# A change to a kernel

A Trainium2 kernel in raw Bass. Each change is traced through the code before it is run; then its result is given, and at the end why.

## The inputs

From the reference program:

~~~python
kernel_name = 'mk_seq_postln_d2_jaxref_r8_f1b02a'
~~~

The reference program's inputs, by name, type and shape:

~~~text
L0_attn_x: float32 [4, 1024, 128]
L0_attn_mask: int32 [4, 256]
L0_attn_Wq: float32 [128, 128]
L0_attn_bq: float32 [128]
L0_attn_Wk: float32 [128, 128]
L0_attn_bk: float32 [128]
L0_attn_Wv: float32 [128, 128]
L0_attn_bv: float32 [128]
L0_attn_Wo: float32 [128, 128]
L0_attn_bo: float32 [128]
L0_ffn_Wq: float32 [128, 2560]
L0_ffn_Wkv: float32 [128, 5120]
L0_ffn_Ws: float32 [128, 40]
L0_ffn_Wd: float32 [128, 40]
L0_ffn_Wo: float32 [64, 640]
L1_attn_Wq: float32 [128, 128]
L1_attn_bq: float32 [128]
L1_attn_Wk: float32 [128, 128]
L1_attn_bk: float32 [128]
L1_attn_Wv: float32 [128, 128]
L1_attn_bv: float32 [128]
L1_attn_Wo: float32 [128, 128]
L1_attn_bo: float32 [128]
L1_ffn_w_r: float32 [128, 1]
L1_ffn_b_r: float32 [1]
L1_ffn_W1: float32 [128, 512]
L1_ffn_b1: float32 [512]
L1_ffn_W2: float32 [512, 128]
L1_ffn_b2: float32 [128]
~~~

## The kernel

This version passes the check below. Parts that the changes do not touch are left out, as marked.

~~~python
import concourse.bass as bass
from concourse import mybir
from contextlib import ExitStack, nullcontext
F32 = mybir.dt.float32
F32R = mybir.dt.float32r
BF16 = mybir.dt.bfloat16
I32 = mybir.dt.int32
ALU = mybir.AluOpType
ACT = mybir.ActivationFunctionType
AX = mybir.AxisListType
P = 128
B, T, D = 4, 1024, 128
NT = T // P
HALF = 512
LN_EPS = 1e-5
H = 16
HD = D // H
ONE = 1
class Steps:
    def __init__(self, eng, sem, base=0):
        self.eng, self.sem, self.base, self.n = eng, sem, base, 0
    def done(self, ins):
        ins.then_inc(self.sem, 1)
        self.n += 1
        return ins
    def settle(self):
        self.eng.wait_ge(self.sem, self.base + self.n)
    def settle_apart(self):
        self.settle()
        self.eng.sem_inc(self.sem, 1)
        self.n += 1
    def link(self, ins):
        self.done(ins)
        self.settle()
def layer_norm_parts(nc, st, y, out, stats, mv, rs, tmp):
    for half in range(2):
# ... lines 37 to 54 left out
    for half in range(2):
# ... lines 56 to 64 left out
LN_STEPS = 3 * NT + 3 + 9
# ... lines 66 to 68 left out
    def names(self, tag):
        def sem(name):
            self.handles.append(self.held.enter_context(self.nc.semaphore(tag + name)))
            return self.handles[-1]
        return sem
    def clear(self, eng):
        numbers = sorted(handle.num for handle in self.handles)
        first = 0
# ... lines 77 to 113 left out
class ExpertFront:
    NH, E, DH, TOP = 8, 5, 64, 3
    NG = 2 * NH
# ... lines 117 to 122 left out
    def __init__(self, nc, ctx, signals, I, tag):
        NH, E, NG = self.NH, self.E, self.NG
        self.nc, self.I, self.tag = nc, I, tag
        held = lambda name, shape: ctx.enter_context(nc.sbuf_tensor(tag + name, shape, F32))
        self.picked, self.xT = held("picked", [P, 2, NT, NH * E]), held("xT", [P, T])
        self.base = self.end = nc.sbuf_base
        sb, sem = self.place, signals.names(tag)
# ... lines 130 to 142 left out
    def place(self, name, shape, dt=F32):
        tensor = self.nc.alloc_sbuf_tensor_at(self.tag + name, shape, dt, offset=self.end)
        size = 2 if dt == BF16 else 4
        for n in shape[1:]:
            size *= n
        self.end += -(-size // 32) * 32
        return tensor.ap()
    def load_gates(self, sp):
        at = self.NH * self.E
# ... lines 152 to 202 left out
    def later_gate_parts(self, dve, b):
        nc, gate, beats, mask = self.nc, self.gate, self.beats, self.mask
        NH, E, NG, DH = self.NH, self.E, self.NG, self.DH
        st = Steps(dve, self.steps, self.steps_of(b))
# ... lines 207 to 238 left out
    def gate_parts(self, dve):
        b = 0
        nc, gate, beats, mask, picked = self.nc, self.gate, self.beats, self.mask, self.picked
        NH, E, NG, DH = self.NH, self.E, self.NG, self.DH
        st = Steps(dve, self.steps)
# ... lines 244 to 278 left out
def linear_into(nc, x_dram, out, ps, ident, I, place, signals, front):
    ctx = ExitStack()
    with ctx:
        sb = lambda name, shape, dt=F32: ctx.enter_context(nc.sbuf_tensor("a_" + name, shape, dt))
        sem = signals.names("a_")
        NG, GH, NH2 = 4, H // 4, NT // 2
# ... lines 285 to 293 left out
        xT = sb("xT", [P, 2, T])
        q, k = sb("q", [P, 2, T]), sb("k", [P, 2, T])
        apart = sb("apart", [P, 2, NH2, GH, P])
        weights = sb("weights", [P, 2, NG, HALF])
# ... lines 298 to 315 left out
        MOMENT_STEPS, NEWTON_STEPS = 2 * NT + 2, 14
# ... lines 317 to 773 left out
def switch_attention(nc, x, kept, ps, ident, I, place, signals, past, front, lead, recips, with_max, tag):
    NH, E, DH, TOP = 8, 5, 64, 3
# ... lines 776 to 779 left out
    NG = 2 * NH
# ... lines 781 to 783 left out
    with ctx:
        sb = lambda name, shape, dt=F32: ctx.enter_context(nc.sbuf_tensor(tag + name, shape, dt))
        sem = signals.names(tag)
# ... lines 787 to 791 left out
        w, wg, xh, xl, g15, picked, xT = front.w, front.wg, front.xh, front.xl, front.g15, front.picked, front.xT
# ... lines 793 to 818 left out
        xT_ps, xT_sb, gate_ps, gate_exp = map(sem, ("xT_ps", "xT_sb", "gate_ps", "gate_exp"))
        proj_ps, mult, tok_rdy, tok_side, side_step = map(sem, ("proj_ps", "mult", "tok_rdy", "tok_side", "side_step"))
# ... lines 821 to 825 left out
        share_rdy, zT_ps, zT_sb, y_rdy = map(sem, ("share_rdy", "zT_ps", "zT_sb", "y_rdy"))
        z_rdy = [sem("z_rdy0"), sem("z_rdy1")]
        norm_steps = sem("norm_steps")
# ... lines 829 to 836 left out
        SHARES = NT * E
        MOMENT_STEPS, NEWTON_STEPS = 2 * NT + 2, 14
# ... lines 839 to 846 left out
        def run_periods(eng, period):
            def batch(b, first, last):
                for h in range(NH):
                    period(b * NH + h, b, h, h % 2,
                           before=(b - 1, NH - 1) if h == 0 else (b, h - 1),
                           ahead=(h + 2) % NH,
# ... lines 853 to 915 left out
        def _(pool):
# ... lines 917 to 965 left out
            def sum_aside(n, t):
                pool.wait_ge(mult, MULT0 + U * n + 2 * t + 2)
                dst = tok[:, n % 4, :, t, :].rearrange("p j (f d) -> p f j d", f=2)
                part = gated[:, t % 2, :, :].rearrange("p f (j d e) -> p f j d e", j=3, e=E)
# ... lines 970 to 1360 left out
        def _(dve):
# ... lines 1362 to 1364 left out
            def gate_part(n, b, h, t, j):
# ... lines 1366 to 1375 left out
                shape = lambda a: a.rearrange("p (j d e) -> p j d e", j=3, e=E)
# ... lines 1377 to 1514 left out
    return ExpertTail(nc=nc, x=x, out=out, ident=ident, z=z[(B - 1) % 2], zT=zT, wo=wo, y=y, norm_tiles=(stats, mv, rs, tmp),
                      o_rdy=o_rdy, z_last=z_last, normed=normed, newton=newton, norm_steps=norm_steps,
                      counts={"o": O0 + B * NH, "z": SHARES, "normed": NT * (B - 1), "newton": NEWTON_STEPS * (B - 1)},
                      rows=[min(P, ED - c * P) for c in range(3)])
def rotary_attention(nc, x, out, ps, ident, I, place, signals, tag):
    G = 4
    NG = H // G
    STEPS = G // 2 * NT
    BS = NG * STEPS
    NP = H // 2
    Z_PIECES = [(kind, half) for half in range(2) for kind in ("turn_out", "project_out")]
    X_PIECES = ([("turn_x", 0), ("turn_x", 1)] + [(kind, half) for kinds in (("q", "q_sw"), ("k", "k_sw")) for half in range(2) for kind in kinds]
                + [("v", 0), ("v", 1)])
    NZ, NX = len(Z_PIECES), len(X_PIECES)
    TURN = 4
# ... lines 1530 to 1532 left out
    with ctx:
        sb = lambda name, shape, dt=F32: ctx.enter_context(nc.sbuf_tensor(tag + name, shape, dt))
        sem = signals.names(tag)
# ... lines 1536 to 1541 left out
        xs, xT, xb = sb("xs", [P, NT, D]), sb("xT", [P, T]), sb("xb", [P, NT, D])
        rot, part = sb("rot", [P, HALF]), sb("part", [P, HALF])
# ... lines 1544 to 1550 left out
        ao, aoT = sb("ao", [P, NT, D]), sb("aoT", [P, T])
        y = sb("y", [P, NT, D])
        stats, mv, rs, tmp = sb("stats", [P, NT, 6]), sb("mv", [P, NT, 2]), sb("rs", [P, NT]), sb("tmp", [P, 2, NT])
        recips, ok, good, total = sb("recips", [P, B * H * NT]), sb("ok", [P, B * H * NT]), sb("good", [P, 1]), sb("total", [1, 1])
        judged = sem("judged")
# ... lines 1556 to 1559 left out
        x_in, filled, used, rope_steps = map(sem, ("x_in", "filled", "used", "rope_steps"))
        xb_rdy, vg_rdy, laid_out, laid_first = map(sem, ("xb_rdy", "vg_rdy", "laid_out", "laid_first"))
        staged = [sem("staged0"), sem("staged1")]
        score_ps, exp_rdy, pv_done, acc_sb, accT_ps, recip_rdy, ao_rdy, norm_steps = map(sem, ("score_ps", "exp", "pv", "acc_sb", "accT_ps", "recip_rdy", "ao_rdy", "norm_steps"))
# ... lines 1564 to 1568 left out
        NORM_STEPS = LN_STEPS + 1
# ... lines 1570 to 1572 left out
        def z_index(b, k):
            return NX + (NZ + NX) * b + k
        def x_index(xb_no, k):
            return k if isinstance(xb_no, int) and xb_no == 0 else z_index(xb_no - 1, NZ + k)
# ... lines 1577 to 1670 left out
        def _(pe):
# ... lines 1672 to 1766 left out
            pe.wait_ge(used, NX)
            pe.sem_inc(filled, NZ)
# ... lines 1769 to 1786 left out
        def _(dve):
            dve.sem_inc(acc_sb, ONE)
            dve.sem_inc(ao_rdy, ONE)
            dve.sem_inc(norm_steps, ONE)
# ... lines 1791 to 1796 left out
            def piece(index, kind, half, b):
# ... lines 1798 to 1801 left out
                if kind == "turn_x":
                    nc.vector.tensor_copy(xT[:, cols], bank).then_inc(used, 1)
                elif kind == "turn_out":
                    nc.vector.tensor_copy(aoT[:, cols], bank).then_inc(used, 1)
                elif kind == "v":
                    nc.vector.tensor_tensor(v[:, bass.ds(b * NT + 4 * half, 4), :], tiles, b_all[:, 0, :].unsqueeze(1).broadcast_to([P, 4, D]), ALU.add).then_inc(used, 1)
# ... lines 1808 to 1816 left out
                else:
                    j = ("q_sw", "k_sw").index(kind)
                    st = Steps(dve, rope_steps, ROPE_STEPS * b + 10 * j + 5 * half)
                    nc.vector.scalar_tensor_tensor(part[:, :], bank, b_col[:, 2 + j:3 + j], sin[:, cols], ALU.add, ALU.mult).then_inc(used, 1)
# ... lines 1821 to 1825 left out
            def norm(b):
                dve.wait_ge(used, z_index(b + 1, NZ) if not (isinstance(b, int) and b == B - 1) else z_index(B, NZ) - NX)
# ... lines 1828 to 1841 left out
            def normalize(b, pair):
# ... lines 1843 to 1848 left out
                for s in range(2):
                    at = pair * 2 * HD + s * HD
                    o = ao[:, :, at:at + HD].rearrange("p (f j) c -> p f j c", f=2)
                    nc.vector.tensor_tensor(o, t5[:, s, :, :, 0:HD], recip[:, s, :, :].unsqueeze(3).broadcast_to([P, 2, 4, HD]), ALU.mult).then_inc(ao_rdy, 1)
            for k, (kind, half) in enumerate(X_PIECES):
                piece(k, kind, half, 0)
            dve.wait_ge(used, NX)
            dve.sem_inc(used, NZ)
# ... lines 1857 to 1877 left out
class ExpertTail:
    PIECES = [("turn", half, c) for half in range(2) for c in range(3)]
    PIECES = PIECES[0:3] + [("project", 0, None)] + PIECES[3:6] + [("project", 1, None)]
# ... lines 1881 to 1884 left out
    def banks_left(self, pe):
        pe.wait_ge(self.o_rdy, self.counts["o"])
    def multiply(self, pe, k, bank):
        nc, (kind, half, c) = self.nc, self.PIECES[k]
        if kind == "turn":
            if c == 0:
                pe.wait_ge(self.z_last, self.counts["z"] // 2 * (half + 1))
# ... lines 1892 to 1899 left out
    def take(self, dve, k, bank):
        nc, (kind, half, c) = self.nc, self.PIECES[k]
        if kind == "turn":
            return nc.vector.tensor_copy(self.zT[0:self.rows[c], c, :], bank[0:self.rows[c], :])
        if half == 0:
            dve.wait_ge(self.normed, self.counts["normed"])
            dve.wait_ge(self.newton, self.counts["newton"])
        at = (B - 1) * NT + 4 * half
        return nc.vector.tensor_tensor(self.y[:, 4 * half:4 * half + 4, :], bank.rearrange("p (t c) -> p t c", t=4), self.x[:, at:at + 4, :], ALU.add)
    def norm(self, dve):
        st = Steps(dve, self.norm_steps)
        layer_norm(self.nc, st, self.y, self.out[:, (B - 1) * NT:B * NT, :], *self.norm_tiles)
        st.settle()
class RotaryLead:
    G = 4
    PIECES = ([("turn_x", 0), ("turn_x", 1)] + [(kind, half) for kinds in (("q", "q_sw"), ("k", "k_sw")) for half in range(2) for kind in kinds]
# ... lines 1916 to 1919 left out
    COUNTS = B * 8 * NT
    def __init__(self, nc, signals, x, ps, ident, I, tag):
        self.nc, self.x, self.I, self.ident, self.bank = nc, x, I, ident, ps[:, 0, :]
        self.base = self.end = nc.sbuf_base
        self.tag = tag
        sem, sb = signals.names(tag), self.place
# ... lines 1926 to 1928 left out
        self.spared = self.end - self.base
        self.cos, self.sin = sb("cos", [P, T]), sb("sin", [P, T])
        self.xT = sb("xT", [P, T])
        self.rot, self.part = sb("rot", [P, HALF]), sb("part", [P, HALF])
# ... lines 1933 to 1944 left out
        self.filled, self.used, self.rope_steps = map(sem, ("filled", "used", "rope_steps"))
        self.vg_rdy, self.laid_out, self.laid_first = map(sem, ("vg_rdy", "laid_out", "laid_first"))
        self.staged = [sem("staged0"), sem("staged1")]
    def place(self, name, shape, dt=F32):
        tensor = self.nc.alloc_sbuf_tensor_at(self.tag + name, shape, dt, offset=self.end)
        size = 4
        for n in shape[1:]:
            size *= n
        self.end += -(-size // 32) * 32
        return tensor.ap()
    def load(self, sp):
        sp.sem_inc(self.laid_out, ONE)
        I, b_col, b_all = self.I, self.b_col, self.b_all
        def column(dst, src, rdy):
            sp.dma_start(dst, I[src].rearrange("(p o) -> p o", o=1)).then_inc(rdy, 16)
        def all_rows(j, src):
            sp.dma_start(b_all[:, j, :], I[src].rearrange("(o n) -> o n", o=1).broadcast_to([P, D])).then_inc(self.v_in, 16)
        sp.dma_start(self.wq[:, :], I["L1_attn_Wq"]).then_inc(self.q_in, 16)
        sp.dma_start(self.wq_sw[:, :], I["L1_attn_Wq_sw"]).then_inc(self.q_in, 16)
        column(b_col[:, 0:1], "L1_attn_bq", self.q_in)
        column(b_col[:, 2:3], "L1_attn_bq_sw", self.q_in)
        sp.dma_start(self.cos[:, :], I["cos"]).then_inc(self.q_in, 16)
        sp.dma_start(self.sin[:, :], I["sin"]).then_inc(self.q_in, 16)
        sp.dma_start(self.wk[:, :], I["L1_attn_Wk"]).then_inc(self.k_in, 16)
        sp.dma_start(self.wk_sw[:, :], I["L1_attn_Wk_sw"]).then_inc(self.k_in, 16)
        column(b_col[:, 1:2], "L1_attn_bk", self.k_in)
        column(b_col[:, 3:4], "L1_attn_bk_sw", self.k_in)
        sp.dma_start(self.wv[:, :], I["L1_attn_Wv"]).then_inc(self.v_in, 16)
        sp.dma_start(self.wo[:, :], I["L1_attn_Wo"]).then_inc(self.v_in, 16)
        all_rows(0, "L1_attn_bv")
        all_rows(1, "L1_attn_bo")
    def lay_out(self, sp, b, groups, laid, js=(0, 1)):
        G = self.G
# ... lines 1978 to 1991 left out
    def multiply(self, pe, k):
        kind, half = self.PIECES[k]
        bank, xT, nc = self.bank, self.xT, self.nc
# ... lines 1995 to 1998 left out
        if kind in ("q", "q_sw", "k", "k_sw"):
# ... lines 2000 to 2009 left out
    def take(self, dve, k):
        kind, half = self.PIECES[k]
        bank, nc, cols = self.bank, self.nc, slice(half * HALF, (half + 1) * HALF)
        rot, part, split, b_col = self.rot, self.part, self.split, self.b_col
        dve.wait_ge(self.filled, k + 1)
        if kind == "turn_x":
            nc.vector.tensor_copy(self.xT[:, cols], bank).then_inc(self.used, 1)
        elif kind == "v":
            if half == 0:
                dve.wait_ge(self.v_in, 16 * 4)
            nc.vector.tensor_tensor(self.v[:, 4 * half:4 * half + 4, :], bank.rearrange("p (t c) -> p t c", t=4), self.b_all[:, 0, :].unsqueeze(1).broadcast_to([P, 4, D]), ALU.add).then_inc(self.used, 1)
        elif kind in ("q", "k"):
            j = "qk".index(kind)
            nc.vector.scalar_tensor_tensor(rot[:, :], bank, b_col[:, j:j + 1], self.cos[:, cols], ALU.add, ALU.mult).then_inc(self.used, 1)
        else:
            j = ("q_sw", "k_sw").index(kind)
            st = Steps(dve, self.rope_steps, 10 * j + 5 * half)
            nc.vector.scalar_tensor_tensor(part[:, :], bank, b_col[:, 2 + j:3 + j], self.sin[:, cols], ALU.add, ALU.mult).then_inc(self.used, 1)
# ... lines 2028 to 2032 left out
    def values(self, pool):
# ... lines 2034 to 2038 left out
        pool.wait_ge(self.clear, 2)
# ... lines 2040 to 2046 stand in the diff
    BS = NG * STEPS
# ... lines 2048 to 2060 stand in the diff
        sb = lead.place
        sem = signals.names(tag)
        wq, wk, wv, wo, wq_sw, wk_sw = lead.wq, lead.wk, lead.wv, lead.wo, lead.wq_sw, lead.wk_sw
        b_col, b_all, cos, sin, xT, rot, part = lead.b_col, lead.b_all, lead.cos, lead.sin, lead.xT, lead.rot, lead.part
        split, keys, queries, v = lead.split, lead.keys, lead.queries, lead.v
        vg, probs, acc, ao = lead.vg, lead.probs, lead.acc, lead.ao
        xb = sb("xb", [P, NT, D])
        aoT = sb("aoT", [P, T])
        y = sb("y", [P, NT, D])
        stats, mv, rs, tmp = sb("stats", [P, NT, 6]), sb("mv", [P, NT, 2]), sb("rs", [P, NT]), sb("tmp", [P, 2, NT])
        own_recips = recips[:, lead.COUNTS:]
# ... lines 2072 to 2078 stand in the diff
        score_ps, exp_rdy, pv_done, acc_sb, accT_ps, recip_rdy, ao_rdy, norm_steps = map(sem, ("score_ps", "exp", "pv", "acc_sb", "accT_ps", "recip_rdy", "ao_rdy", "norm_steps"))
        unit_b = [ps[:, WIDE * k:WIDE * (k + 1), :] for k in range(NU)]
        acc_b, piece_b = ps[:, 6, :], ps[:, 7, :]
        NORM_STEPS = LN_STEPS + 1
# ... lines 2083 to 2091 stand in the diff
                at.update({PIECE_STEPS[k]: (NX + k, "tail", k, b) for k in range(NE)})
            else:
# ... lines 2094 to 2099 stand in the diff
        def units_for(tiles):
            return -(-tiles // WIDE)
        def turned_at(b, i):
            return b * NP + (i - TURN) // NT if i >= TURN else max(b * NP - 1, 0)
        def batches(eng, body):
# ... lines 2105 to 2108 left out
        def _(sp):
            def stage(b, g):
                if b * NG + g > 1:
                    sp.wait_ge(score_ps, ONE + units_for((b * NG + g - 1) * STEPS * G))
                lead.stage(sp, b, g)
            lead.lay_out(sp, 0, (1, NG), laid_out)
            def batch(b, first, last):
                sp.wait_ge(laid_out, ONE + 16 * 8 * (b + 1))
# ... lines 2117 to 2122 stand in the diff
                stage(b, 3)
# ... lines 2124 to 2130 stand in the diff
            pool.wait_ge(clear, 3)
            nc.gpsimd.memset(vg[1][:, :, :, HD:HD + 1], 1.0).then_inc(clear, 1)
            pool.wait_ge(clear, 4)
            def residual(b):
# ... lines 2135 to 2141 stand in the diff
                        at = (g * G + hh) * HD
                        nc.gpsimd.tensor_copy(vg[g % 2][:, :, hh, 0:HD], v[:, bass.ds(b * NT, NT), at:at + HD]).then_inc(vg_rdy, 1)
# ... lines 2144 to 2147 left out
        def _(act):
            act.sem_inc(exp_rdy, ONE)
            for u in range(UNITS):
                n, slot = len(tiles_of(u)), WIDE * u % RING
                spent = tiles_of(u)[-1] - RING
                if spent >= 0:
                    act.wait_ge(pv_done, ONE + STEPS + spent // G + 1)
                act.wait_ge(score_ps, ONE + u + 1)
                nc.scalar.activation(probs[:, slot:slot + n, :], unit_b[u % NU][:, 0:n, :], ACT.Exp, scale=float(HD) ** -0.5).then_inc(exp_rdy, 1)
        @block.tensor
        def _(pe):
            pe.sem_inc(score_ps, ONE)
            pe.sem_inc(pv_done, ONE + STEPS)
            def piece(index, kind, half, b, turned=0):
                bank = piece_b
                if turned:
                    pe.wait_ge(ao_rdy, ONE + turned)
                pe.wait_ge(used, index)
                c = half * HALF
                if kind == "turn_out" and half == 0:
                    pe.wait_ge(ao_rdy, ONE + NP * (b + 1))
# ... lines 2169 to 2174 stand in the diff
                for j in range(4):
# ... lines 2176 to 2181 stand in the diff
                        last = nc.tensor.matmul(cols, xT[:, t * P:(t + 1) * P], wv[:, :], start=True, stop=True)
                    elif kind == "project_out":
                        last = nc.tensor.matmul(cols, aoT[:, t * P:(t + 1) * P], wo[:, :], start=True, stop=True)
# ... lines 2185 to 2199 left out
            def products(b, i):
                par, kt, pair = i // STEPS % 2, i % NT, i // NT
                pe.wait_ge(exp_rdy, ONE + units_for(G * (b * BS + i + 1)))
                if i % STEPS == 0:
                    pe.wait_ge(vg_rdy, ONE + G * (b * NG + i // STEPS + 1))
# ... lines 2205 to 2219 left out
            pe.wait_ge(used, NX)
# ... lines 2221 to 2242 left out
            def left():
# ... lines 2244 to 2249 left out
                pe.wait_ge(used, z_index(B, NZ) - NX)
                pe.wait_ge(judged, 5)
            return left()
        @block.vector
        def _(dve):
            dve.sem_inc(acc_sb, ONE)
            dve.sem_inc(ao_rdy, ONE)
            dve.sem_inc(norm_steps, ONE)
            def piece(index, kind, half, b):
                bank = piece_b
                dve.wait_ge(filled, index + 1)
                cols = slice(half * HALF, (half + 1) * HALF)
# ... lines 2262 to 2269 stand in the diff
                    nc.vector.tensor_tensor(v[:, bass.ds(b * NT + 4 * half, 4), :], tiles, b_all[:, 0, :].unsqueeze(1).broadcast_to([P, 4, D]), ALU.add).then_inc(used, 1)
                elif kind == "project_out":
# ... lines 2272 to 2279 left out
                else:
                    j = ("q_sw", "k_sw").index(kind)
                    st = Steps(dve, rope_steps, ROPE_STEPS * b + 10 * j + 5 * half)
                    nc.vector.scalar_tensor_tensor(part[:, :], bank, b_col[:, 2 + j:3 + j], sin[:, cols], ALU.add, ALU.mult).then_inc(used, 1)
# ... lines 2284 to 2286 left out
                    st.link(nc.vector.tensor_tensor(split[:, 2 * j + 1, cols], rot[:, :], split[:, 2 * j, cols].bitcast(F32), ALU.subtract))
                    dve.sem_inc(rope_steps, 2)
            def norm(b):
                dve.wait_ge(used, z_index(b + 1, NZ) if not (isinstance(b, int) and b == B - 1) else z_index(B, NZ) - NX)
                st = Steps(dve, norm_steps, ONE + NORM_STEPS * b)
# ... lines 2292 to 2297 stand in the diff
            def normalize(b, pair):
                n = b * NP + pair
# ... lines 2300 to 2306 left out
                nc.vector.tensor_tensor(o, sums[:, :, :, 0:HD], recip.unsqueeze(3).broadcast_to([P, 4, G, HD]), ALU.mult).then_inc(ao_rdy, 1)
            dve.wait_ge(used, NX)
            def batch(b, first, last):
                at = pieces(b, first, last)
                for i in range(BS):
# ... lines 2312 to 2314 left out
                    if i % NT == TURN and not (first and i < NT):
                        normalize(*before)
                    if i in at:
# ... lines 2318 to 2323 stand in the diff
            batches(dve, batch)
            copy_acc(B - 1, NP - 1)
            normalize(B - 1, NP - 1)
            def left():
                counted = safe_parts(nc, dve, judged, recips[:, :], ok[:, :], good)
                for k, (kind, half) in enumerate(Z_PIECES):
                    next(counted, None)
                    piece(z_index(B, k) - NX, kind, half, B - 1)
                    if k == 0:
                        yield
                raise_flag(nc, dve, judged, acc_b[0:1, 0:P], total, P * (lead.COUNTS + B * H * NT), flag[0:1, 2:3])
# ... lines 2335 to 2355 stand in the diff
    ctx = ExitStack()
    with ctx:
        sb = lambda name, shape, dt=F32: ctx.enter_context(nc.sbuf_tensor(tag + name, shape, dt))
        sem = signals.names(tag)
        w1, w2, b1, b2, wr, br = weights.w1, weights.w2, weights.b1, weights.b2, weights.wr, weights.br
        if kept_from is not None:
            sb("spared", [P, spared // 4])
        xT = sb("xT", [P, 2, T])
        w_row, w_col, ge = sb("w_row", [P, 2, T]), sb("w_col", [P, 2, NT]), sb("ge", [P, 2, T])
        count, sel, weight = sb("count", [P, NT]), sb("sel", [P, 2, NT]), sb("weight", [P, 2, NT])
        hid = sb("hid", [P, NB, T])
        shifts, kept = sb("shifts", [P, NT, D]), sb("kept", [P, 2, NT, D])
# ... lines 2368 to 2371 left out
        r_in, w1_in, w2_in, b2_in = weights.r_in, weights.w1_in, weights.w2_in, weights.b2_in
        turned, xT_sb, row_ps, row_sb, col_ps, col_sb = map(sem, ("turned", "xT_sb", "row_ps", "row_sb", "col_ps", "col_sb"))
        hid_ps, hid_sb, blk_ps = map(sem, ("hid_ps", "hid_sb", "blk_ps"))
        counts, chosen, scaled, kept_rdy, y_rdy = map(sem, ("counts", "chosen", "scaled", "kept", "y"))
        moments, newton, normed, norm_steps = map(sem, ("moments", "newton", "normed", "norm_steps"))
        out_done = [sem(f"out_done{b}") for b in range(B)]
        piece_b = [ps[:, 0, :], ps[:, 1, :]]
# ... lines 2379 to 2388 stand in the diff
                sp.dma_start(out_dram[b].rearrange("(t p) c -> p t c", p=P), yo[:, b % 2, :, :]).then_inc(out_done[b], 16)
            last = out_dram[B - 1].rearrange("(t p) c -> p t c", p=P)
            sp.wait_ge(normed, NT * B - NT // 2)
            sp.dma_start(last[:, NT // 2:, :], yo[:, (B - 1) % 2, NT // 2:, :]).then_inc(out_done[B - 1], 16)
            sp.wait_ge(norm_steps, 10 + NT // 2)
# ... lines 2394 to 2398 left out
        def _(pool):
            if past is not None:
                past.clear(pool)
# ... lines 2402 to 2412 stand in the diff
            def inverse_roots(b):
                pool.wait_ge(moments, MOMENT_STEPS * (b + 1))
                st = Steps(pool, newton, NEWTON_STEPS * b)
# ... lines 2416 to 2430 left out
        def _(act):
            nc.scalar.preload_act_table(ACT.Gelu)
            def copy_x(b):
                for half in range(2):
                    act.wait_ge(turned, 2 * b + half + 1)
                    if b >= 2 and half == 0:
                        act.wait_ge(hid_ps, NB * (b - 1))
# ... lines 2438 to 2449 stand in the diff
                act.wait_ge(hid_ps, NB * b + n + 1)
# ... lines 2451 to 2453 left out
            def finish_norm(b):
                act.wait_ge(newton, NEWTON_STEPS * (b + 1))
                if b >= 2:
                    act.wait_ge(out_done[b - 2], 16)
# ... lines 2458 to 2471 stand in the diff
                if b:
                    finish_norm(b - 1)
            act.wait_ge(norm_steps, 10)
# ... lines 2475 to 2477 left out
        @block.tensor
# ... lines 2479 to 2499 stand in the diff
            def expand(b, n):
                if NB * b + n >= 2:
# ... lines 2502 to 2507 stand in the diff
            def contract(b):
# ... lines 2509 to 2511 left out
                for half in range(2):
                    if b:
                        pe.wait_ge(y_rdy, NT * (b - 1) + NT // 2 * (half + 1))
                    for j in range(4):
                        t = 4 * half + j
                        for n in range(NB):
                            last = nc.tensor.matmul(blk_b[half][:, j * P:(j + 1) * P], hid[:, n, t * P:(t + 1) * P], w2[:, n, :], start=(n == 0), stop=(n == NB - 1))
# ... lines 2519 to 2529 stand in the diff
                    turn_x(b + 1)
                if b == 0:
                    next(left, None)
# ... lines 2533 to 2579 stand in the diff
                    dve.wait_ge(moments, MOMENT_STEPS * b)
# ... lines 2581 to 2593 left out
            def last_norm(b):
# ... lines 2595 to 2597 left out
                for _ in range(3):
                    st.link(nc.vector.tensor_tensor(half_step, rs[:, :], rs[:, :], ALU.mult))
                    st.link(nc.vector.scalar_tensor_tensor(half_step, half_step, -0.5, var, ALU.mult, ALU.mult))
                    st.link(nc.vector.scalar_tensor_tensor(rs[:, :], half_step, 1.5, rs[:, :], ALU.add, ALU.mult))
                st.link(nc.vector.scalar_tensor_tensor(shift[:, :], mv[:, :, 0], -1.0, rs[:, :], ALU.mult, ALU.mult))
                assert st.n == 10, st.n
                dve.wait_ge(out_done[b - 2], 16)
# ... lines 2605 to 2617 stand in the diff
                for half in range(2):
# ... lines 2619 to 2622 left out
def redo_all(nc, r1, kept, out_dram, ps, ident, I, pasts, flag):
    signals = Signals(nc)
    sem = signals.names("redo_")
    met, cleared, restored = sem("met"), sem("cleared"), sem("restored")
    for past in pasts:
        past.release()
    expert, rotary, depth = Programs(), Programs(), Programs()
    with nc.sbuf_tensor("redo_recips", [P, RotaryLead.COUNTS], F32) as recips:
        switch_attention(nc, r1, None, ps, ident, I, nullcontext(expert), signals, None, None, None, recips, True, "b_redo_")
    held = ExitStack()
    with held:
# ... lines 2634 to 2640 stand in the diff
        block = held.enter_context(nc.Block())
        @block.sync
        def _(sp):
            with only_if(sp, flag):
                sp.wait_ge(cleared, 1)
                sp.dma_start(r1[:, :, :], kept[:, :, :]).then_inc(restored, 16)
# ... lines 2647 to 2705 left out
def program(nc, I, out_dram):
    ctx = ExitStack()
    with ctx:
        ps = ctx.enter_context(nc.psum_tensor("banks", [P, 8, HALF], F32))
        ident = ctx.enter_context(nc.sbuf_tensor("ident", [P, P], F32))
        flag = ctx.enter_context(nc.sbuf_tensor("flag", [1, 4], I32))
        r1 = ctx.enter_context(nc.sbuf_tensor("r1", [P, B * NT, D], F32))
        kept = nc.dram_tensor("r1_kept", [P, B * NT, D], F32).ap()
        linear, middle, depth = (Signals(nc) for _ in range(3))
        with ExitStack() as held:
            recips = held.enter_context(nc.sbuf_tensor("recips", [P, RotaryLead.COUNTS + B * H * NT], F32))
            front = ExpertFront(nc, held, middle, I, "b_")
            linear_into(nc, I["L0_attn_x"], r1, ps, ident, I, nc.Block(), linear, front)
# ... lines 2719 to 2728 stand in the diff
                    expert.sync_body(sp)
                    rotary.sync_body(sp)
                    ending.sync_body(sp)
# ... lines 2732 to 2752 left out
    ident = np.eye(P, dtype=np.float32)
# ... lines 2754 to 2804 left out
~~~

## The check

Each version is built for the chip and then run in the instruction-level simulator with its race detector on. The run must end, and the outputs must be finite and agree with the reference within bounds. A version can fail by a data race, a semaphore race, a deadlock, NaN or inf, wrong values, a read of memory that it has not written, or a refusal by the build. The simulator fills memory that was never written with NaN and refuses most reads of bytes that still belong to an earlier tile.

## Change 1, to the kernel above

~~~diff
--- before.py
+++ after.py
@@ -2040,7 +2040,7 @@
         pool.wait_ge(self.used, len(self.PIECES))
         for hh in range(self.G):
             nc.gpsimd.tensor_copy(vg[:, :, hh, 0:HD], self.v[:, 0:NT, hh * HD:(hh + 1) * HD]).then_inc(self.vg_rdy, 1)
-def rotary_led(nc, x, ps, ident, place, signals, lead, tail, ahead, recips, flag, tag):
+def rotary_led(nc, x, ps, ident, place, signals, lead, tail, weights_of, recips, flag, I, tag):
     G = 4
     NG = H // G
     STEPS = G // 2 * NT
@@ -2048,13 +2048,15 @@
     NP = H // 2
     Z_PIECES = [(kind, half) for half in range(2) for kind in ("turn_out", "project_out")]
     X_PIECES = lead.PIECES
-    NZ, NX, NE = len(Z_PIECES), len(X_PIECES), len(tail.PIECES)
+    D_PIECES = [("router_turn", 0), ("router_row", 0), ("router_turn", 1), ("router_row", 1), ("router_column", 0)]
+    NZ, NX, NE, ND = len(Z_PIECES), len(X_PIECES), len(tail.PIECES), len(D_PIECES)
     TURN = 3
     NORM_AT = 14
     NU, WIDE, RING = 2, lead.WIDE, lead.RING
     TILES = B * BS * G
     UNITS = -(-TILES // WIDE)
-    PIECE_STEPS = [i for i in range(5, STEPS * NG, 2) if i % NT != TURN][:NE + NX]
+    PIECE_STEPS = [i for i in range(5, STEPS * NG, 2) if i % NT != TURN][:NZ + NX + ND]
+    RANK_AT, RANK_STEPS = 58, NT + 2
     TAIL_NORM = 30
     ctx = ExitStack()
     with ctx:
@@ -2072,7 +2074,11 @@
         ok, good, total = sb("ok", [P, lead.COUNTS + B * H * NT]), sb("good", [P, 1]), sb("total", [1, 1])
         lead.kept_from = lead.end
         out = sb("r3", [P, B * NT, D])
-        judged = sem("judged")
+        w_col, count = sb("w_col", [P, NT]), sb("count", [P, NT])
+        sel, weight = sb("sel", [P, B - 1, NT]), sb("weight", [P, B - 1, NT])
+        weights = weights_of(lead)
+        w_row, ge = aoT, y[:, :, :].rearrange("p t c -> p (t c)")
+        judged, ranked = sem("judged"), sem("ranked")
         clear, filled, used, rope_steps = lead.clear, lead.filled, lead.used, lead.rope_steps
         vg_rdy, laid_out, staged = lead.vg_rdy, lead.laid_out, lead.staged
         xb_rdy = sem("xb_rdy")
@@ -2083,9 +2089,13 @@
         ROPE_STEPS = lead.ROPE_STEPS
         DMAS = 2
         def z_index(b, k):
-            return NX + NE - NZ + (NZ + NX) * b + k
+            if b == 0:
+                return NX + NE - NZ + k
+            return NX + NE + NX + (NZ + NX + ND) * (b - 1) + k
         def x_index(b, k):
             return z_index(b - 1, NZ + k)
+        def d_index(b, k):
+            return z_index(b, NZ + (NX if b + 1 < B else 0) + k)
         def pieces(b, first, last):
             at = {}
             if first:
@@ -2094,6 +2104,8 @@
                 at.update({PIECE_STEPS[k]: (z_index(b, k), kind, half, b - 1) for k, (kind, half) in enumerate(Z_PIECES)})
             if not last:
                 at.update({PIECE_STEPS[(NE if first else NZ) + k]: (x_index(b + 1, k), kind, half, b + 1) for k, (kind, half) in enumerate(X_PIECES)})
+            if not first:
+                at.update({PIECE_STEPS[NZ + NX + k]: (d_index(b, k), kind, half, b - 1) for k, (kind, half) in enumerate(D_PIECES)})
             return at
         def tiles_of(u):
             return range(WIDE * u, min(WIDE * (u + 1), TILES))
@@ -2117,6 +2129,8 @@
                 if not first:
                     stage(b, 0)
                 stage(b, 1)
+                if b == 1:
+                    weights.load_router(sp, I)
                 stage(b, 2)
                 if not last:
                     lead.lay_out(sp, b + 1, (0, NG), laid_out, (0,))
@@ -2124,7 +2138,7 @@
                 if not last:
                     lead.lay_out(sp, b + 1, (0, NG), laid_out, (1,))
             batches(sp, batch)
-            ahead(sp)
+            weights.load(sp, I)
         @block.gpsimd
         def _(pool):
             nc.gpsimd.memset(vg[1][:, :, :, :], 0.0).then_inc(clear, 1)
@@ -2135,7 +2149,7 @@
                 pool.wait_ge(used, z_index(b, NZ))
                 nc.gpsimd.tensor_tensor(xb[:, :, :], x[:, bass.ds(b * NT, NT), :], b_all[:, 1, :].unsqueeze(1).broadcast_to([P, NT, D]), ALU.add).then_inc(xb_rdy, 1)
             def batch(b, first, last):
-                pool.wait_ge(used, NX if first else z_index(b, 0))
+                pool.wait_ge(used, NX if first else x_index(b, NX))
                 for g in range(1 if first else 0, NG):
                     pool.wait_ge(pv_done, ONE + STEPS * (b * NG + g))
                     for hh in range(G):
@@ -2169,6 +2183,14 @@
                 if kind in ("q", "q_sw", "k", "k_sw"):
                     w = {"q": wq, "q_sw": wq_sw, "k": wk, "k_sw": wk_sw}[kind]
                     last = nc.tensor.matmul(bank, w[:, :], xT[:, c:c + HALF], start=True, stop=True)
+                if kind == "router_row":
+                    pe.wait_ge(weights.r_in, 16 * 2)
+                    last = nc.tensor.matmul(bank, weights.wr[:, :], xT[:, c:c + HALF], start=True, stop=True)
+                if kind == "router_turn":
+                    pe.wait_ge(norm_steps, ONE + NORM_STEPS * (b + 1))
+                if kind == "router_column":
+                    for t in range(NT):
+                        last = nc.tensor.transpose(bank[:, t:t + 1], w_row[0:1, t * P:(t + 1) * P], ident[0:1, 0:1])
                 if kind == "tail":
                     tail.multiply(pe, half, bank).then_inc(filled, 1)
                     return
@@ -2176,6 +2198,8 @@
                     t, cols = 4 * half + j, bank[:, j * P:(j + 1) * P]
                     if kind == "turn_x":
                         last = nc.tensor.transpose(cols, x[:, b * NT + t, :], ident[:, :])
+                    elif kind == "router_turn":
+                        last = nc.tensor.transpose(cols, out[:, b * NT + t, :], ident[:, :])
                     elif kind == "turn_out":
                         last = nc.tensor.transpose(cols, ao[:, t, :], ident[:, :])
                     elif kind == "v":
@@ -2262,8 +2286,14 @@
                 tiles = bank.rearrange("p (t c) -> p t c", t=4)
                 if kind == "tail":
                     tail.take(dve, half, bank).then_inc(used, 1)
-                elif kind == "turn_x":
+                elif kind in ("turn_x", "router_turn"):
                     nc.vector.tensor_copy(xT[:, cols], bank).then_inc(used, 1)
+                elif kind == "router_row":
+                    if half == 0:
+                        dve.wait_ge(weights.r_in, 16 * 2)
+                    nc.vector.tensor_scalar(w_row[:, cols], bank, weights.br[:, 0:1], None, ALU.add).then_inc(used, 1)
+                elif kind == "router_column":
+                    nc.vector.tensor_copy(w_col[:, :], bank[:, 0:NT]).then_inc(used, 1)
                 elif kind == "turn_out":
                     nc.vector.tensor_copy(aoT[:, cols], bank).then_inc(used, 1)
                 elif kind == "v":
@@ -2292,6 +2322,19 @@
                 layer_norm(nc, st, y, out[:, bass.ds(b * NT, NT), :], stats, mv, rs, tmp)
                 st.settle_apart()
                 assert st.n == NORM_STEPS, st.n
+            def rank(b, part):
+                st = Steps(dve, ranked, RANK_STEPS * (b - 1))
+                st.n = 2 * part
+                if part == 0:
+                    dve.wait_ge(used, d_index(b, ND))
+                for t in range(2 * part, 2 * part + 2):
+                    st.link(nc.vector.tensor_scalar(ge, w_row[:, :], w_col[:, t:t + 1], None, ALU.is_ge, ALU.add, accum_out=count[:, t:t + 1]))
+            def choose(b):
+                st = Steps(dve, ranked, RANK_STEPS * (b - 1))
+                st.n = NT
+                st.link(nc.vector.tensor_scalar(sel[:, b - 1, :], count[:, :], float(T // 2), None, ALU.is_lt))
+                st.link(nc.vector.tensor_scalar(weight[:, b - 1, :], sel[:, b - 1, :], -1.0, 2.0, ALU.mult, ALU.add))
+                assert st.n == RANK_STEPS, st.n
             def copy_acc(b, pair):
                 dve.wait_ge(pv_done, ONE + STEPS + NT * (b * NP + pair + 1))
                 nc.vector.tensor_copy(acc[:, pair % 2, :], acc_b).then_inc(acc_sb, 1)
@@ -2318,6 +2361,10 @@
                         piece(*at[i])
                     if i == NORM_AT and not first:
                         norm(b - 1)
+                    if RANK_AT <= i < RANK_AT + NT // 2 and not first:
+                        rank(b, i - RANK_AT)
+                    if i == RANK_AT + NT // 2 and not first:
+                        choose(b)
                     if i == TAIL_NORM and first:
                         dve.wait_ge(used, NX + NE)
                         tail.norm(dve)
@@ -2335,21 +2382,22 @@
                 yield
                 norm(B - 1)
             return left()
-    return out
+    return out, weights, (sel, weight, ranked, RANK_STEPS)
 class DepthWeights:
     def __init__(self, sb, sem):
         self.w1, self.w2 = sb("w1", [P, 4 * P]), sb("w2", [P, 4, D])
         self.b1, self.b2 = sb("b1", [P, 4]), sb("b2", [P, D])
         self.wr, self.br = sb("wr", [P, P]), sb("br", [P, 1])
         self.r_in, self.w1_in, self.w2_in, self.b2_in = map(sem, ("r_in", "w1_in", "w2_in", "b2_in"))
-    def load(self, sp, I):
+    def load_router(self, sp, I):
         sp.dma_start(self.wr[:, :], I["L1_ffn_w_r"]).then_inc(self.r_in, 16)
         sp.dma_start(self.br[:, :], I["L1_ffn_b_r"].rearrange("(o n) -> o n", o=1).broadcast_to([P, 1])).then_inc(self.r_in, 16)
+    def load(self, sp, I):
         sp.dma_start(self.w1[:, :], I["L1_ffn_W1"]).then_inc(self.w1_in, 16)
         sp.dma_start(self.b1[:, :], I["L1_ffn_b1"]).then_inc(self.w1_in, 16)
         sp.dma_start(self.b2[:, :], I["L1_ffn_b2"].rearrange("(o n) -> o n", o=1).broadcast_to([P, D])).then_inc(self.b2_in, 16)
         sp.dma_start(self.w2[:, :, :], I["L1_ffn_W2"].rearrange("(n p) c -> p n c", p=P)).then_inc(self.w2_in, 16)
-def depth_lead(nc, x, out_dram, ps, ident, I, place, signals, past, weights, kept_from, spared, tag):
+def depth_lead(nc, x, out_dram, ps, ident, I, place, signals, past, weights, kept_from, spared, routed, tag):
     FF = 512
     NB = FF // P
     K = T // 2
@@ -2379,10 +2427,21 @@
         hid_b = [ps[:, i:i + 2, :].rearrange("p a n -> p (a n)") for i in (2, 4)]
         blk_b = [ps[:, 6, :], ps[:, 7, :]]
         MOMENT_STEPS, NEWTON_STEPS = 2 * NT + 2, 14
+        FIRST = B - 1 if routed else 0
+        def sel_of(b):
+            return routed[0][:, b, :] if b < FIRST else sel[:, b % 2, :]
+        def weight_of(b):
+            return routed[1][:, b, :] if b < FIRST else weight[:, b % 2, :]
+        def choice(eng, b, n):
+            if b < FIRST:
+                eng.wait_ge(routed[2], routed[3] * (b + 1))
+            else:
+                eng.wait_ge(chosen, 2 * (b - FIRST) + n)
         block = ctx.enter_context(place)
         @block.sync
         def _(sp):
             if kept_from is None:
+                weights.load_router(sp, I)
                 weights.load(sp, I)
             for b in range(B - 1):
                 sp.wait_ge(normed, NT * (b + 1))
@@ -2402,11 +2461,11 @@
             def keep(b):
                 if b == 0:
                     pool.wait_ge(b2_in, 16)
-                pool.wait_ge(chosen, 2 * b + 2)
+                choice(pool, b, 2)
                 if b >= 2:
                     pool.wait_ge(y_rdy, NT * (b - 1))
-                nc.gpsimd.tensor_tensor(kept[:, b % 2, :, :], x[:, b * NT:(b + 1) * NT, :], weight[:, b % 2, :].unsqueeze(2).broadcast_to([P, NT, D]), ALU.mult).then_inc(scaled, 1)
-                nc.gpsimd.tensor_tensor(shifts[:, :, :], b2[:, :].unsqueeze(1).broadcast_to([P, NT, D]), sel[:, b % 2, :].unsqueeze(2).broadcast_to([P, NT, D]), ALU.mult).then_inc(scaled, 1)
+                nc.gpsimd.tensor_tensor(kept[:, b % 2, :, :], x[:, b * NT:(b + 1) * NT, :], weight_of(b).unsqueeze(2).broadcast_to([P, NT, D]), ALU.mult).then_inc(scaled, 1)
+                nc.gpsimd.tensor_tensor(shifts[:, :, :], b2[:, :].unsqueeze(1).broadcast_to([P, NT, D]), sel_of(b).unsqueeze(2).broadcast_to([P, NT, D]), ALU.mult).then_inc(scaled, 1)
                 pool.wait_ge(scaled, 2 * b + 2)
                 nc.gpsimd.tensor_tensor(kept[:, b % 2, :, :], kept[:, b % 2, :, :], shifts[:, :, :], ALU.add).then_inc(kept_rdy, 1)
                 pool.wait_ge(kept_rdy, b + 1)
@@ -2438,12 +2497,13 @@
                     cols = slice(half * HALF, (half + 1) * HALF)
                     nc.scalar.copy(xT[:, b % 2, cols], piece_b[half]).then_inc(xT_sb, 1)
             def copy_rows(b):
-                if b == 0:
+                n = b - FIRST
+                if n == 0:
                     act.wait_ge(r_in, 16 * 2)
-                if b >= 2:
-                    act.wait_ge(counts, NT * (b - 1))
+                if n >= 2:
+                    act.wait_ge(counts, NT * (n - 1))
                 for half in range(2):
-                    act.wait_ge(row_ps, 2 * b + half + 1)
+                    act.wait_ge(row_ps, 2 * n + half + 1)
                     cols = slice(half * HALF, (half + 1) * HALF)
                     nc.scalar.activation(w_row[:, b % 2, cols], piece_b[half], ACT.Identity, bias=br[:, 0:1]).then_inc(row_sb, 1)
             def hidden(b, n):
@@ -2458,14 +2518,15 @@
                 for t in range(NT):
                     nc.scalar.activation(yo[:, b % 2, t, :], y[:, b % 2, t, :], ACT.Identity, bias=shift[:, t:t + 1], scale=rs[:, t:t + 1]).then_inc(normed, 1)
             copy_x(0)
-            copy_rows(0)
+            if FIRST == 0:
+                copy_rows(0)
             act.wait_ge(w1_in, 16 * 2)
             for b in range(B):
                 hidden(b, 0)
                 if b + 1 < B:
                     copy_x(b + 1)
                 hidden(b, 1)
-                if b + 1 < B:
+                if FIRST <= b + 1 < B:
                     copy_rows(b + 1)
                 hidden(b, 2)
                 hidden(b, 3)
@@ -2479,21 +2540,23 @@
         def _(pe, left=iter(())):
             def turn_x(b):
                 for half in range(2):
-                    if b and half == 0:
-                        pe.wait_ge(col_sb, b)
-                    if b and half == 1:
-                        pe.wait_ge(row_sb, 2 * b)
+                    if b and b <= FIRST:
+                        pe.wait_ge(xT_sb, 2 * b)
+                    if b > FIRST and half == 0:
+                        pe.wait_ge(col_sb, b - FIRST)
+                    if b > FIRST and half == 1:
+                        pe.wait_ge(row_sb, 2 * (b - FIRST))
                     for j in range(4):
                         last = nc.tensor.transpose(piece_b[half][:, j * P:(j + 1) * P], x[:, b * NT + 4 * half + j, :], ident[:, :])
                     last.then_inc(turned, 1)
             def router_row(b):
-                if b == 0:
+                if b == FIRST:
                     pe.wait_ge(r_in, 16 * 2)
                 for half in range(2):
                     pe.wait_ge(xT_sb, 2 * b + half + 1)
                     nc.tensor.matmul(piece_b[half], wr[:, :], xT[:, b % 2, half * HALF:(half + 1) * HALF], start=True, stop=True).then_inc(row_ps, 1)
             def router_column(b):
-                pe.wait_ge(row_sb, 2 * b + 2)
+                pe.wait_ge(row_sb, 2 * (b - FIRST) + 2)
                 for t in range(NT):
                     last = nc.tensor.transpose(piece_b[0][:, t:t + 1], w_row[0:1, b % 2, t * P:(t + 1) * P], ident[0:1, 0:1])
                 last.then_inc(col_ps, 1)
@@ -2502,6 +2565,8 @@
                     pe.wait_ge(hid_sb, NB * b + n - 1)
                 if b == 0 and n == 0:
                     pe.wait_ge(w1_in, 16 * 2)
+                if n == 0:
+                    pe.wait_ge(xT_sb, 2 * b + 2)
                 for s in range(0, T, HALF):
                     last = nc.tensor.matmul(hid_b[n % 2][:, s:s + HALF], w1[:, n * P:(n + 1) * P], xT[:, b % 2, s:s + HALF], start=True, stop=True)
                 last.then_inc(hid_ps, 1)
@@ -2519,11 +2584,13 @@
                     last.then_inc(blk_ps, 1)
             turn_x(0)
             next(left, None)
-            router_row(0)
+            if FIRST == 0:
+                router_row(0)
             next(left, None)
-            router_column(0)
+            if FIRST == 0:
+                router_column(0)
+            expand(0, 0)
             for b in range(B):
-                expand(b, 0)
                 if b == 0:
                     next(left, None)
                 if b + 1 < B:
@@ -2533,47 +2600,50 @@
                 expand(b, 1)
                 if b == 0:
                     next(left, None)
-                if b + 1 < B:
+                if FIRST <= b + 1 < B:
                     router_row(b + 1)
                 expand(b, 2)
                 for _ in left:
                     pass
                 expand(b, 3)
+                if FIRST <= b + 1 < B:
+                    router_column(b + 1)
                 if b + 1 < B:
-                    router_column(b + 1)
+                    expand(b + 1, 0)
                 contract(b)
         @block.vector
         def _(dve, left=iter(())):
             def take_column(b):
-                dve.wait_ge(col_ps, b + 1)
+                dve.wait_ge(col_ps, b - FIRST + 1)
                 nc.vector.tensor_copy(w_col[:, b % 2, :], piece_b[0][:, 0:NT]).then_inc(col_sb, 1)
             def choose(b):
-                dve.wait_ge(col_sb, b + 1)
-                dve.wait_ge(row_sb, 2 * b + 2)
-                if b:
-                    dve.wait_ge(chosen, 2 * b)
+                n = b - FIRST
+                dve.wait_ge(col_sb, n + 1)
+                dve.wait_ge(row_sb, 2 * n + 2)
+                if n:
+                    dve.wait_ge(chosen, 2 * n)
                 for t in range(NT):
-                    if NT * b + t >= 2:
-                        dve.wait_ge(counts, NT * b + t - 1)
+                    if NT * n + t >= 2:
+                        dve.wait_ge(counts, NT * n + t - 1)
                     nc.vector.tensor_scalar(ge[:, t % 2, :], w_row[:, b % 2, :], w_col[:, b % 2, t:t + 1], None, ALU.is_ge, ALU.add,
                                             accum_out=count[:, t:t + 1]).then_inc(counts, 1)
-                dve.wait_ge(counts, NT * (b + 1))
-                if b >= 2:
+                dve.wait_ge(counts, NT * (n + 1))
+                if n >= 2:
                     dve.wait_ge(y_rdy, NT * (b - 1))
                     dve.wait_ge(scaled, 2 * (b - 1))
                 nc.vector.tensor_scalar(sel[:, b % 2, :], count[:, :], float(K), None, ALU.is_lt).then_inc(chosen, 1)
-                dve.wait_ge(chosen, 2 * b + 1)
+                dve.wait_ge(chosen, 2 * n + 1)
                 nc.vector.tensor_scalar(weight[:, b % 2, :], sel[:, b % 2, :], -1.0, 2.0, ALU.mult, ALU.add).then_inc(chosen, 1)
             def gather(b, half):
                 dve.wait_ge(blk_ps, 2 * b + half + 1)
                 if half == 0:
                     dve.wait_ge(kept_rdy, b + 1)
-                    dve.wait_ge(chosen, 2 * b + 1)
+                    choice(dve, b, 1)
                     if b >= 2:
                         dve.wait_ge(normed, NT * (b - 1))
                 for j in range(4):
                     t = 4 * half + j
-                    nc.vector.scalar_tensor_tensor(y[:, b % 2, t, :], blk_b[half][:, j * P:(j + 1) * P], sel[:, b % 2, t:t + 1], kept[:, b % 2, t, :], ALU.mult, ALU.add).then_inc(y_rdy, 1)
+                    nc.vector.scalar_tensor_tensor(y[:, b % 2, t, :], blk_b[half][:, j * P:(j + 1) * P], sel_of(b)[:, t:t + 1], kept[:, b % 2, t, :], ALU.mult, ALU.add).then_inc(y_rdy, 1)
             def moment_stats(b, st, half):
                 dve.wait_ge(y_rdy, NT * b + NT // 2 * (half + 1))
                 if b and half == 0:
@@ -2605,13 +2675,15 @@
                 for t in range(NT // 2):
                     st.done(nc.vector.tensor_scalar(yo[:, b % 2, t, :], y[:, b % 2, t, :], mv[:, t, 0:1], rs[:, t:t + 1], ALU.subtract, ALU.mult))
             next(left, None)
-            take_column(0)
+            if FIRST == 0:
+                take_column(0)
             next(left, None)
-            choose(0)
+            if FIRST == 0:
+                choose(0)
             for _ in left:
                 pass
             for b in range(B):
-                if b + 1 < B:
+                if FIRST <= b + 1 < B:
                     take_column(b + 1)
                     choose(b + 1)
                 st = Steps(dve, moments, MOMENT_STEPS * b)
@@ -2634,7 +2706,7 @@
         r3 = held.enter_context(nc.sbuf_tensor("redo_r3", [P, B * NT, D], F32))
         rotary_attention(nc, r1, r3, ps, ident, I, nullcontext(rotary), signals, "c_redo_")
         weights = DepthWeights(lambda name, shape: held.enter_context(nc.sbuf_tensor("d_redo_" + name, shape, F32)), sem)
-        depth_lead(nc, r3, out_dram, ps, ident, I, nullcontext(depth), signals, None, weights, None, 0, "d_redo_")
+        depth_lead(nc, r3, out_dram, ps, ident, I, nullcontext(depth), signals, None, weights, None, 0, None, "d_redo_")
         def meet(eng, count):
             eng.drain().then_inc(met, 1)
             eng.wait_ge(met, 5 * count)
@@ -2719,10 +2791,10 @@
             expert, rotary, ending = Programs(), Programs(), Programs()
             lead = RotaryLead(nc, middle, r1, ps, ident, I, "c_")
             tail = switch_attention(nc, r1, kept, ps, ident, I, nullcontext(expert), middle, linear, front, lead, recips[:, 0:lead.COUNTS], False, "b_")
-            r3 = rotary_led(nc, r1, ps, ident, nullcontext(rotary), middle, lead, tail, lambda sp: weights.load(sp, I), recips, flag, "c_")
-            weights = DepthWeights(lambda name, shape: lead.place("d_" + name, shape), depth.names("d_"))
+            weights_of = lambda lead: DepthWeights(lambda name, shape: lead.place("d_" + name, shape), depth.names("d_"))
+            r3, weights, routed = rotary_led(nc, r1, ps, ident, nullcontext(rotary), middle, lead, tail, weights_of, recips, flag, I, "c_")
             linear.release()
-            depth_lead(nc, r3, out_dram, ps, ident, I, nullcontext(ending), depth, None, weights, lead.kept_from, lead.spared, "d_")
+            depth_lead(nc, r3, out_dram, ps, ident, I, nullcontext(ending), depth, None, weights, lead.kept_from, lead.spared, routed, "d_")
             with nc.Block() as block:
                 @block.sync
                 def _(sp):
~~~

### Trace

1. Hunks in order:
   - `rotary_led`: new signature, `D_PIECES` (5 pieces), longer `PIECE_STEPS`, `RANK_AT=58`, `RANK_STEPS=10`.
   - New SBUF `w_col`, `count`, `sel`, `weight` after `out`. Depth weights are placed here. `w_row` aliases `aoT`, `ge` aliases `y`. New semaphore `ranked`.
   - `z_index`, `x_index`, `d_index`, `pieces`: new numbering of `filled`/`used`.
   - SP: `load_router` in batch 1, `weights.load` after the batches. Pool: `used` target `x_index(b, NX)`.
   - PE and DVE: router turn, row and column through bank 7; `rank`, `choose`.
   - `depth_lead`: `FIRST = 3` when routed. Counters of `row_ps`, `row_sb`, `col_ps`, `chosen`, `counts` shift, `keep` and `gather` use `choice`, `expand(b+1, 0)` precedes `contract(b)`, and `turn_x` waits on `xT_sb`.
   - Redo path passes `None`; `program` passes `routed`.

2. Are there enough piece steps? STEPS is 16 and NG 4, so i runs over odd 5..63 without residues of 3: 5,7,9,13,15,17,21,23,25,29,31,33,37,39,41,45,47,49,53,55,57,61,63, which is 23. NZ+NX+ND = 4+12+5 = 21, ending at 57. The D pieces sit at 47,49,53,55,57, ranks at 58..61, the choice at 62. Batch 0 uses NE+NX = 20. No overlap.

3. Indices. `z_index(0,k)=16+k`, so `x_index(1,k)=20+k`, up to 31. `z_index(1,0)=32`, `d_index(1,0)=48`, `z_index(2,0)=53`, `z_index(3,0)=74`. In batch 3, `d_index(3,0)=78`, ending at 82. The leftover pieces start at `z_index(4,0)-NX = 32+63-12 = 83`. Contiguous. The Pool target for batch 2 is `x_index(2,12)=48`, which covers the v pieces.

4. Aliases in rotary. `aoT` is last read by `project_out` by step 13; the row piece writes it at 49 after a `filled` wait. `y` is read by `norm` at step 14, which settles before `rank` writes it at 58. The next writes to both are on DVE, after the linked ranks. `xT` is rewritten after the v matmuls, whose `filled` DVE has waited for. These close.

5. Router pieces. PE waits `norm_steps >= ONE + NORM_STEPS*(b+1)` with b meaning batch-1, the value left by `settle_apart` of that norm. `wr` and `br` are covered by `r_in >= 32` on PE and DVE. `rank` part 0 waits `used >= 53` in batch 1, after `w_col` and both rows. `ranked` goes 8 then 10, matching RANK_STEPS. PSUM is read by DVE only, so the operands are legal.

6. Can the router load in batch 1 land on memory the expert tail still uses? SP has passed `score_ps >= ONE+units_for(256)`, so batch 0's scores are done. PE reached them past pieces at 25..55, whose `used` waits, from the piece at 33 on, follow `tail.norm` at step 30 on DVE. Ordered.

7. Depth PE and ACT. `turn_x(1)` waits `xT_sb >= 2`, so banks 0 and 1 have been read. `expand(1,0)` waits `hid_sb >= 3`, so hidden(0,2) has left banks 2-3. For batch 3, `row_ps` 1,2, `row_sb` 2 and `col_ps` 1 match `n = 0`. DVE takes the column before gather(2), and PE issues it before contract(2), so there is no cycle. `expand(1,0)` now precedes `contract(0)`, so `hid_ps` no longer implies that `hid[:, 0]` has been read. The lines between that wait and the activation are left out, so that point is undecided.

8. Depth Pool. `keep(0)` writes `kept` and `shifts`. Before, it had `pool.wait_ge(chosen, 2 * b + 2)`, with `chosen` raised by DVE after the rotary batches, the column, and part of `left`. What memory is this? `depth_lead` reserves `spared` bytes and then lays its tensors over the lead's region below `kept_from`. From the end of `spared`: xT 8192, w_row 8192, w_col 64, ge 8192, count, sel and weight about 160, hid 16384. So `shifts` starts near +41 KB and `kept` covers about +45 to +53 KB. The lead's own tensors there begin with cos, sin, xT, rot, part (20480 minus the shared halves: 4096*3 + 2048*2 = 16384), followed by others on left-out lines, among them split, keys, queries, v, vg, probs, acc, ao. With four planes of T fp32, `split` alone takes 16 KB, putting about +32 KB and beyond on the attention's working tensors.

9. What orders Pool's write now? `choice(pool, 0, 2)` waits `ranked >= 10`, reached at step 62 of batch 1. The other wait is `b2_in >= 16`. `weights.load` follows SP's last stage, which waits `score_ps >= ONE+units_for(14*64)`: 14 of 16 groups scored. Pool's last rotary copy waits `pv_done >= ONE + STEPS*15`; pv_done starts at ONE+STEPS, so 14 groups of products are done. Groups 14 and 15 may then still be in progress: PE reads staged keys and queries for group 15 and the probs ring, and DVE reads acc. `past` is None, so no further Pool wait appears before `keep(0)`.

10. Does another line hold it? `kept_rdy` and `scaled` are Pool's own. `y_rdy` applies only for b >= 2. Bank waits belong to PE and DVE, and Pool's last `used` wait, for 78, is met by the piece at step 13 of batch 3, before groups 14 and 15. `keep(1)` is equally free, needing `ranked >= 20`. The Trainium skill's architecture page says engines run in parallel and meet only through semaphores, so the later queue position of depth work orders nothing here. The exact tenant of those 12 KB lies on left-out lines. If it were only `v`, whose readers are Pool's own copies, no PE read would be at stake. With keys, queries, vg or probs there, it is unordered.

11. Weighing: piece numbering, rank counts and shifted depth counters all close. The strongest fault is the removed `chosen` wait for `keep(0)`, which also ordered Pool behind the end of rotary attention and now does not. The `hid` reuse depends on an unseen wait. The forecast is a data race on SBUF shared by the depth stage and the attention's last groups, with residual doubt from the unseen layout.

Verdict before the run: it fails with a data race (chance of passing: 37 in 100).

### Result

The version failed with a data race.

~~~text
RaceCondition: Single-core race (core 0)
WRITE(d_kept) without proper synchronization with prior op READ(c_vg0_2627) which is PE instruction #7415, but this WRITE is only synchronized with PE instructions through #7405.
Prior Instruction I-17503 :  PE Matmult wait:S[c_acc_sb]>=29 out=[dt.float32@banks_set+3072:[[4096, 32], [1, 512]]] in=[dt.float32@c_probs_2630_set+5632:[[7680, 128], [1, 512]], dt.float32@c_vg0_2627_set:[[1024, 128], [1, 32]]] start_tensor_calc=True stop_tensor_calc=False tile_size=(128, 32) tile_position=(0, 0) 
Current Instruction I-4098 :  PL TensorTensor wait:S[c_ranked]>=10 out=[dt.float32@d_kept_set:[[2048, 128], [1, 1024]]] in=[dt.float32@c_r3_2643_set:[[4096, 128], [1, 1024]], dt.float32@c_weight_2647_set:[[24, 128], [1, 8], [0, 128]]] op=AluOpType.mult  update:S[d_scaled]++1
~~~

## Trying a fix

Steps 8 to 10 found it: `d_kept`, behind only `c_ranked>=10`, overwrites `c_vg0` while PE #7415 reads it; Pool's ordering ends at PE #7405. Pool needs a depth-stage PE count. Step 7's `hid` reuse lost its order likewise, so it gets a `blk_ps` wait.

~~~diff
--- before.py
+++ after.py
@@ -2462,4 +2462,5 @@
                 if b == 0:
                     pool.wait_ge(b2_in, 16)
+                    pool.wait_ge(hid_ps, 1)
                 choice(pool, b, 2)
                 if b >= 2:
@@ -2509,4 +2510,6 @@
             def hidden(b, n):
                 act.wait_ge(hid_ps, NB * b + n + 1)
+                if b and n == 0:
+                    act.wait_ge(blk_ps, 2 * b)
                 if b and n == 0:
                     act.wait_ge(blk_ps, 2 * b)
~~~

The first `hid_ps` increment follows every attention product in PE's queue, so `keep(0)` no longer meets `c_vg0`; `expand(0, 0)` needs nothing from `keep`. The `blk_ps` count of two per batch restores the old order of `contract(b - 1)` before the next `hid[:, 0]` write, without a cycle, since that contraction waits only on earlier batches. The residual risk is unseen layout or a second hidden race; passing is likely. Chance of passing: 82 in 100.

The patched version passed the check.

The run confirms that the `d_kept` race is gone; the patched version was not run on a chip. `hid_ps` orders more than the fault needs: it also follows `w1_in` and two parts of `left`; PE's `turned` in `turn_x(0)` would do against the reported read. "behind only `c_ranked>=10`" is false: `b2_in` is also waited for. That `hid` lost its order, and that the `blk_ps` wait restores it, is false: the context lines of the second hunk show the same wait already standing in `hidden`, so the added lines only repeat it and order nothing new. That `contract` waits "only on earlier batches" is a guess at left-out lines.

## Why change 1 failed

The Trainium skill's architecture page gives the rule: engines run in parallel and meet only through semaphores. Its TensorE page adds that matmuls complete in program order, so one later PE count covers all earlier products. Before the change, `pool.wait_ge(chosen, 2 * b + 2)` stood behind PE's router column, and so behind rotary's products. A chip could be harmed too, by overwritten V operands, depending on timing.

The trace in hindsight. Steps 8 and 9 decided it and hold: the waits left to Pool cover 14 of 16 groups, and the blamed matmul belongs to group 14. In step 9, "DVE reads acc" does not follow from the printed code: `copy_acc` reads `acc_b` and writes `acc`. Step 8's offsets recount to 41184 bytes past `spared` for `shifts` and 45280 to 53472 for `kept`; the tenants there rested on left-out placement lines, and the message names `vg0` as one of them. Step 10 kept that doubt open fairly. Step 7 left the reuse of `hid` undecided on unseen lines; the `blk_ps` wait that the second hunk shows as context stands on those lines and orders the reuse, so there was no second fault there.

To carry over. When a result is moved to an earlier stage and its consumer's wait moves with it, check what else the old wait ordered, above all for the consumer's first write into SBUF taken over from the stage still running.
